# Closing layer normalisation: which engine runs it, and the semaphores between it and the output stores

A Trainium2 kernel in raw Bass, reviewed for correctness before it was run.

## The reference

~~~python
import numpy as np
import jax
import jax.numpy as jnp
def _softmax(x, axis=-1):
    return jax.nn.softmax(x, axis=axis)
def _gelu(x):
    return jax.nn.gelu(x, approximate=True)
def _silu(x):
    return jax.nn.silu(x)
def _sigmoid(x):
    return jax.nn.sigmoid(x)
def _layernorm(x, axis=-1, eps=1e-05):
    m = jnp.mean(x, axis=axis, keepdims=True)
    v = jnp.var(x, axis=axis, keepdims=True)
    return (x - m) / jnp.sqrt(v + eps)
def _scatter_add(tgt, idx, src, axis=0):
    return tgt.at[idx].add(src)
def _segment_sum(src, seg, n):
    return jax.ops.segment_sum(src, seg, n)
kernel_name = 'mk_adj_resnorm_d1_adj_r2_0a16bd'
def setup_inputs(seed: int=0):
    np.random.seed(seed)
    _w = jnp.asarray
    def _rec_inputs():
        import jax
        import jax.numpy as jnp
        _gk = jax.random.key(seed)
        x = -0.000929 + 1 * jax.random.normal(jax.random.fold_in(_gk, 1), (2048, 256), jnp.float32)
        _w = (1.0 + jnp.arange(2048, dtype=jnp.float32)) ** (-0.5)
        _w = _w / _w.mean()
        _pij = jnp.clip(0.000976562 * _w[:, None] * _w[None, :], 0.0, 1.0)
        _a = jax.random.uniform(jax.random.fold_in(_gk, 2), (2048, 2048)) < _pij
        _af = _a.astype(jnp.float32)
        _af = _af * jax.random.uniform(jax.random.fold_in(_gk, 3), (2048, 2048), jnp.float32, 0.05, 5.22011)
        adj = _af
        return (x, adj)
    x, adj = _rec_inputs()
    def _L0_gnn_setup():
        import jax, jax.numpy as jnp
        import numpy as np
        N = 1024
        HID = 256
        H = 8
        key = jax.random.key(seed)
        ks = jax.random.split(key, 8)
        x = jax.random.normal(ks[0], (N, HID), dtype=jnp.float32)
        sp = jax.random.normal(ks[1], (N, N), dtype=jnp.float32)
        zero_mask = jax.random.uniform(ks[2], (N, N)) < 0.2
        spatial_encoding = jnp.where(zero_mask, 0.0, sp)
        edge_encoding = jax.random.normal(ks[3], (N, N), dtype=jnp.float32)
        s = 1.0 / np.sqrt(HID)
        Wq = jax.random.normal(ks[4], (HID, HID * H), dtype=jnp.float32) * s
        Wk = jax.random.normal(ks[5], (HID, HID * H), dtype=jnp.float32) * s
        Wv = jax.random.normal(ks[6], (HID, HID * H), dtype=jnp.float32) * s
        Wout = jax.random.normal(ks[7], (HID * H, HID), dtype=jnp.float32) * (1.0 / np.sqrt(HID * H))
        return {'x': x, 'spatial_encoding': spatial_encoding, 'edge_encoding': edge_encoding, 'Wq': Wq, 'Wk': Wk, 'Wv': Wv, 'Wout': Wout}
    _L0_gnn_all = _L0_gnn_setup()
    _L0_gnn_in = {k: v for k, v in _L0_gnn_all.items() if k in ('Wq', 'Wk', 'Wv', 'Wout')}
    del _L0_gnn_all
    return {'x': x, 'adj': adj, 'L0_gnn_Wq': _L0_gnn_in['Wq'], 'L0_gnn_Wk': _L0_gnn_in['Wk'], 'L0_gnn_Wv': _L0_gnn_in['Wv'], 'L0_gnn_Wout': _L0_gnn_in['Wout']}
def reference(x, adj, L0_gnn_Wq, L0_gnn_Wk, L0_gnn_Wv, L0_gnn_Wout):
    import jax
    import jax.numpy as jnp
    def _L0_gnn_ref(x, spatial_encoding, edge_encoding, Wq, Wk, Wv, Wout):
        import jax, jax.numpy as jnp
        import numpy as np
        N = 1024
        HID = 256
        H = 8
        n, d = x.shape
        h = Wq.shape[1] // d
        scale = d ** (-0.5)
        q = (x @ Wq).reshape(h, n, d)
        k = (x @ Wk).reshape(h, n, d)
        v = (x @ Wv).reshape(h, n, d)
        a = jnp.einsum('hnd,hmd->hnm', q, k) * scale
        a = a + spatial_encoding + edge_encoding
        mask = spatial_encoding == 0.0
        a = jnp.where(mask, -1000000.0, a)
        a = jax.nn.softmax(a, axis=-1)
        a = jnp.where(mask, 0.0, a)
        out = jnp.einsum('hnm,hmd->hnd', a, v)
        out = out.transpose(1, 0, 2).reshape(n, h * d)
        return out @ Wout
    x = _layernorm(x + _L0_gnn_ref(x, adj, adj, L0_gnn_Wq, L0_gnn_Wk, L0_gnn_Wv, L0_gnn_Wout), axis=-1)
    return x
_drawn_inputs = setup_inputs
def setup_inputs(seed=0):
    import zlib
    import numpy as np
    out = dict(_drawn_inputs(seed))
    spreads = {}
    factors = {}
    for name, (base, spread) in spreads.items():
        noise = np.random.default_rng([zlib.crc32(name.encode()), seed]).standard_normal(out[name].shape)
        drawn = base * np.exp(spread * noise) if base else spread * noise
        out[name] = jnp.asarray(drawn.astype(out[name].dtype))
    for name, factor in factors.items():
        out[name] = (out[name] * factor).astype(out[name].dtype)
    return out
~~~

## The kernel before

This version passed the check below.

~~~python
from contextlib import ExitStack
import numpy as np
import concourse.bass as bass
from concourse import mybir
ALU = mybir.AluOpType
ACT = mybir.ActivationFunctionType
AX = mybir.AxisListType
F32 = mybir.dt.float32
F32R = mybir.dt.float32r
BF16 = mybir.dt.bfloat16
P = 128
HIDDEN = 256
HEADS = 8
N = 2048
ROWS = N // HEADS
BLOCKS = N // ROWS
KC = HIDDEN // P
TILES = N // P
GROUP = 4
GROUPS = TILES // GROUP
GN = GROUP * P
BANK = 512
CHUNKS = N // BANK
HALF = N // 2
HJ = HALF // BLOCKS
EPS = 1e-5
MASKED = -1.0e6
BIG = -(2.0 ** 100)
NONE = -1.0e38
Q_SCALE = HIDDEN ** -0.5 / 2
UNITS = ([("v", c) for c in range(BLOCKS)] + [("q", c) for c in range(2, BLOCKS)]
         + [("q", c) for c in range(2)] + [("k", c) for c in range(BLOCKS)])
NU = len(UNITS)
AHEAD = list(range(NU - BLOCKS - 2, NU))
RING = 6
RAW = 3
SPLIT = 2
BIAS = 4
PT = 3
MASKS = 4
NORMED = (range(TILES // 2), range(TILES // 2, TILES))
def schedule():
    units = iter(range(NU))
    def unit():
        return ("unit", next(units))
    steps = []
    for g in range(GROUPS):
        for n in range(GROUP * CHUNKS):
            steps.append(("score", g, n // CHUNKS, n % CHUNKS))
            if g == 0 and n in VALUES_AFTER:
                steps.append(unit())
        steps += [unit(), unit(), ("turn", g, 0), ("out", g - 1, 0), ("turn", g, 1), ("out", g - 1, 1)]
        for j in range(TILES):
            steps += [("turn", g, j + PT - 1)] if j + PT - 1 < TILES else []
            steps += [("wout",)] if g == j == 0 else []
            steps.append(("weigh", g, j))
            if g == GROUPS - 1 and j % 2 == 0:
                steps.append(unit())
        if g == GROUPS - 2:
            steps += [("x", kc) for kc in range(KC)]
    return steps
VALUES_AFTER = (1, 2, 4, 6, 8, 10, 12, 14)
HEAD = schedule()
START = [("x", kc) for kc in range(KC)] + [("unit", k) for k in AHEAD]
FIRST = [s for s in HEAD if s[:2] != ("out", -1)]
END = [("out", -1, b) for b in range(2)]
HANDED = ("score", "unit", "x", "out", "turn")
HALVED = ("unit", "x", "turn")
def bias_schedule():
    start, work = {}, {}
    def do(where, s, *what):
        where.setdefault(s, []).append(what)
    for half in range(2):
        for n, what in ((3, "mask"), (4, "count"), (7, "add")):
            do(start, START[n + 2 * half], what, 0, half)
        do(work, ("score", 0, 0, half), "mask", 1, half)
        do(work, ("score", 0, 0, half + 1), "count", 1, half)
        do(work, ("score", 0, 0, 2 + half), "add", 1, half)
        do(work, ("score", 0, 0, 2 + half), "mask", 2, half)
        do(work, ("score", 0, half, 3 - 3 * half), "count", 2, half)
        do(work, ("score", 0, 1, 2 * half), "mask", 3, half)
        do(work, ("score", 0, 1, 2 * half + 1), "count", 3, half)
    do(work, ("score", 0, 0, 3), "pass", 1)
    for g in range(GROUPS):
        for i in range(2):
            t = GROUP * g + i + 2
            do(work, ("score", g, i, CHUNKS - 1), "add", t, 0)
            do(work, ("score", g, i + 1, 1), "add", t, 1)
            do(work, ("score", g, i + 1, 1), "pass", t)
        if g:
            for half in range(2):
                do(work, ("score", g, 0, half), "mask", GROUP * g + 3, half)
                do(work, ("score", g, 0, half), "count", GROUP * g + 3, half)
        if g < GROUPS - 1:
            for i in range(2):
                t, j = GROUP * (g + 1) + i, 5 * i + 3
                for half in range(2):
                    do(work, ("turn", g, j + 2 * half), "mask", t, half)
                    do(work, ("turn", g, j + 2 * half), "count", t, half)
                    do(work, ("turn", g, j + 2 + 2 * half), "add", t, half)
                do(work, ("turn", g, j + 4), "pass", t)
            for half in range(2):
                do(work, ("turn", g, TILES - 3 + 2 * half), "mask", GROUP * (g + 1) + 2, half)
                do(work, ("turn", g, TILES - 3 + 2 * half), "count", GROUP * (g + 1) + 2, half)
    return start, work
def numbers(steps, kinds):
    return {s: n for n, s in enumerate([s for s in steps if s[0] in kinds])}
BANK_NO, START_BANK_NO, FIRST_BANK_NO = (numbers(steps, HANDED) for steps in (HEAD, START, FIRST))
HI_NO, START_HI_NO = numbers(HEAD, HALVED), numbers(START, HALVED)
BANKS, START_BANKS, FIRST_BANKS = len(BANK_NO), len(START_BANK_NO), len(FIRST_BANK_NO)
BEFORE_LOOP = START_BANKS + FIRST_BANKS
HIS, START_HIS = len(HI_NO), len(START_HI_NO)
START_UNITS = len(AHEAD)
START_BIAS, FIRST_BIAS = bias_schedule()
assert BANKS % RING == 0 and NU % RAW == 0 and NU % SPLIT == 0
def build(nc, x, adj, wq, wk, wv, wout, out):
    adj_rows = adj.rearrange("(s p c) m -> c s p m", p=P, c=BLOCKS)
    x_rows = x.rearrange("(s p c) d -> c p s d", p=P, c=BLOCKS)
    out_rows = out.rearrange("(s p c) d -> c p s d", p=P, c=BLOCKS)
    weights = {"q": wq, "k": wk, "v": wv}
    bias_kept = nc.dram_tensor("bias_kept", (TILES, P, N), F32, kind="Internal").ap()
    with ExitStack() as ctx:
        def sb(name, shape, dt=F32):
            return ctx.enter_context(nc.sbuf_tensor(name, shape, dt))
        def sem(name):
            return ctx.enter_context(nc.semaphore(name))
        kt = sb("kt", [P, 2, KC, N], F32R)
        vv = sb("vv", [P, 2, TILES, HIDDEN], F32R)
        qt = sb("qt", [P, 2, KC, GN], F32R)
        xt = sb("xt", [P, 2, KC, ROWS], F32R)
        pt = sb("pt", [P, PT, 2, GN], F32R)
        ot = sb("ot", [P, 2, KC, GN], F32R)
        w_split = sb("w_split", [P, SPLIT, 2, KC, HIDDEN], F32R)
        wout_split = sb("wout_split", [P, 2, KC, HIDDEN], F32R)
        w_raw = sb("w_raw", [P, RAW, KC, HIDDEN])
        wout_raw = sb("wout_raw", [P, KC, HIDDEN])
        x_raw = sb("x_raw", [P, ROWS // P, HIDDEN])
        bias = sb("bias", [P, BIAS, N])
        mask = sb("mask", [P, MASKS, HALF], BF16)
        probs = sb("probs", [P, GROUP, N])
        y = sb("y", [P, TILES, HIDDEN])
        ident = sb("ident", [P, P])
        maxima = sb("maxima", [P, CHUNKS])
        top = sb("top", [P, 1])
        shift = sb("shift", [P, GROUP])
        masked_sum = sb("masked_sum", [P, TILES, 2])
        unmasked = sb("unmasked", [P, 1])
        floor = sb("floor", [P, TILES])
        masked = sb("masked", [P, TILES])
        exp_sum = sb("exp_sum", [P, GROUP + 1])
        masked_arg = sb("masked_arg", [P, GROUP])
        masked_exp = sb("masked_exp", [P, GROUP])
        masked_part = sb("masked_part", [P, GROUP])
        denom = sb("denom", [P, GROUP])
        inv_denom = sb("inv_denom", [P, GROUP])
        stats = sb("stats", [P, TILES, 6])
        moments = sb("moments", [P, TILES, 2])
        var_eps = sb("var_eps", [P, TILES])
        std = sb("std", [P, TILES])
        inv_std = sb("inv_std", [P, TILES])
        ring = ctx.enter_context(nc.psum_tensor("ring", [P, RING, BANK], F32))
        ot_acc = ctx.enter_context(nc.psum_tensor("ot_acc", [P, KC, BANK], F32))
        y_loaded = sem("y_loaded")
        x_loaded = sem("x_loaded")
        wout_loaded = sem("wout_loaded")
        wout_hi_ready = sem("wout_hi_ready")
        wout_ready = sem("wout_ready")
        w_loaded = [sem(f"w_loaded{s}") for s in range(RAW)]
        start_loaded = [sem(f"start_loaded{n}") for n in range(START_UNITS)]
        w_hi_ready = sem("w_hi_ready")
        w_ready = sem("w_ready")
        adj_loaded = [sem(f"adj_loaded{s}") for s in range(4)]
        mask_ready = sem("mask_ready")
        mask_counted = sem("mask_counted")
        bias_ready = {"pool": sem("bias_ready_pool"), "dve": sem("bias_ready_dve")}
        bias_stored = [sem(f"bias_stored{s}") for s in range(2)]
        bias_loaded = [sem(f"bias_loaded{s}") for s in range(BIAS)]
        bias_used = sem("bias_used")
        ident_ready = sem("ident_ready")
        bank_full = sem("bank_full")
        bank_free = sem("bank_free")
        hi_ready = sem("hi_ready")
        shift_ready = sem("shift_ready")
        exp_ready = sem("exp_ready")
        masked_arg_ready = sem("masked_arg_ready")
        masked_exp_ready = sem("masked_exp_ready")
        ot_full = sem("ot_full")
        ot_hi_ready = sem("ot_hi_ready")
        ot_ready = sem("ot_ready")
        step = sem("step")
        first_step = sem("first_step")
        pool_step = sem("pool_step")
        dve_gate = sem("dve_gate")
        var_ready = sem("var_ready")
        std_ready = sem("std_ready")
        inv_std_ready = sem("inv_std_ready")
        out_ready = [sem("out_ready_pool"), sem("out_ready_dve")]
        stored = sem("stored")
        def is_first(h):
            return isinstance(h, int) and h == 0
        def is_end(h):
            return isinstance(h, int) and h == HEADS
        def bank_no(h, s):
            if h is None:
                return START_BANK_NO[s] + 1
            if is_first(h):
                return START_BANKS + FIRST_BANK_NO[s] + 1
            if is_end(h):
                return (HEADS - 1) * BANKS + BEFORE_LOOP + END.index(s) + 1
            return h * BANKS + (BEFORE_LOOP - BANKS + BANK_NO[s] + 1)
        def hi_no(h, s):
            return START_HI_NO[s] + 1 if h is None else h * HIS + (START_HIS + HI_NO[s] + 1)
        def unit_no(h, k):
            return AHEAD.index(k) + 1 if h is None else h * NU + (START_UNITS + k + 1)
        def unit_raw(h, k):
            if h is None:
                i, n = divmod(AHEAD.index(k), CHUNKS)
                return probs[:, i, n * BANK:(n + 1) * BANK].rearrange("p (k n) -> p k n", k=KC)
            return w_raw[:, k % RAW, :, :]
        def unit_split(h, k):
            if h is None:
                n = AHEAD.index(k) % BLOCKS
                return vv[:, :, KC * n:KC * (n + 1), :]
            return w_split[:, k % SPLIT, :, :, :]
        def unit_loaded(h, k):
            if h is None:
                return start_loaded[AHEAD.index(k)], 16
            return w_loaded[k % RAW], h * (NU // RAW * 16) + (k // RAW + 1) * 16
        def bank_of(h, s):
            if h is None or is_first(h) or is_end(h):
                return ring[:, (bank_no(h, s) - 1) % RING, :]
            return ring[:, (BEFORE_LOOP + BANK_NO[s]) % RING, :]
        def two(ap):
            return ap.rearrange("p (a b) -> p a b", a=2)
        def split_of(h, s):
            if s[0] == "x":
                return [xt[:, part, s[1], :] for part in range(2)], bank_of(h, s)[:, 0:ROWS], 1.0
            if s[0] == "turn":
                return [pt[:, s[2] % PT, part, :] for part in range(2)], bank_of(h, s), 1.0
            kind, c = UNITS[s[1]]
            if kind == "k":
                dst = [kt[:, part, :, c * ROWS:(c + 1) * ROWS] for part in range(2)]
            elif kind == "v":
                dst = [vv[:, part, 2 * c:2 * c + 2, :] for part in range(2)]
            else:
                dst = [qt[:, part, :, c % 2 * ROWS:(c % 2 + 1) * ROWS] for part in range(2)]
            return dst, two(bank_of(h, s)), Q_SCALE if kind == "q" else 1.0
        EXPS = GROUP + 1
        def tile_ends(s):
            return s[0] == "score" and s[3] == CHUNKS - 1
        def bias_slot(first, t):
            return bias[:, t % 2 if first else t % BIAS, :]
        def adj_slot(k):
            return bias[:, 2 + k % 4 // 2, k % 2 * HALF:(k % 2 + 1) * HALF]
        def maker(k):
            return "dve" if k % 2 or k < 4 else "pool"
        def wait_for_bias(eng, k):
            eng.wait_ge(bias_ready[maker(k)], sum(maker(n) == maker(k) for n in range(k + 1)))
        def add_bias(eng, k):
            t = k // 2
            eng.wait_ge(mask_counted, k + 1)
            if t >= 2:
                eng.wait_ge(bias_used, BIAS + t - 1)
                eng.wait_ge(bias_stored[t % 2], 16 * (t // 2))
            dst = bias_slot(True, t).rearrange("p (c i) -> p c i", c=BLOCKS)
            eng.tensor_tensor(dst[:, :, k % 2 * HJ:(k % 2 + 1) * HJ],
                              adj_slot(k).rearrange("p (i c) -> p c i", c=BLOCKS),
                              mask[:, k % MASKS, :].rearrange("p (i c) -> p c i", c=BLOCKS),
                              ALU.add).then_inc(bias_ready[maker(k)], 1)
        def normalise(eng, part, t):
            last = eng.tensor_scalar(y[:, t, :], y[:, t, :], moments[:, t, 0:1], inv_std[:, t:t + 1],
                                     ALU.subtract, ALU.mult)
            if t % 2:
                last.then_inc(out_ready[part], 1)
        block = ctx.enter_context(nc.Block())
        @block.sync
        def _(sp):
            def load_x(first_row):
                sp.dma_start(x_raw[:, :, :], x[bass.ds(first_row, ROWS), :].rearrange(
                    "(s p) d -> p s d", p=P)).then_inc(x_loaded, 16)
            def load_unit(h, k):
                kind, c = UNITS[k]
                if h is not None and not (is_first(h) and k < RAW):
                    sp.wait_ge(w_ready, unit_no(h, k))
                sp.dma_start(unit_raw(h, k), weights[kind].rearrange(
                    "(k p) n -> p k n", p=P)[:, :, c * HIDDEN:(c + 1) * HIDDEN]
                             ).then_inc(unit_loaded(h, k)[0], 16)
            def load_adj(k):
                if k >= 4:
                    wait_for_bias(sp, k - 4)
                sp.dma_start(adj_slot(k), adj_rows[k // 4, k // 2 % 2, :, k % 2 * HALF:(k % 2 + 1) * HALF]
                             ).then_inc(adj_loaded[k % 4], 16)
            def store_bias(t):
                for k in (2 * t, 2 * t + 1):
                    wait_for_bias(sp, k)
                sp.dma_start(bias_kept[t], bias_slot(True, t)).then_inc(bias_stored[t % 2], 16)
            def pass_bias(t):
                if t + 2 < TILES:
                    load_adj(2 * t + 4)
                    load_adj(2 * t + 5)
                store_bias(t)
            def load_bias(h, t):
                sp.wait_ge(bias_used, h * TILES + t + 1)
                sp.dma_start(bias_slot(False, t), bias_kept[t]).then_inc(bias_loaded[t % BIAS], 16)
            def begin(h):
                sp.wait_ge(bank_full, bank_no(None if is_first(h) else h - 1, ("x", KC - 1)))
                load_x(((h + 1) % HEADS) * ROWS)
                sp.wait_ge(wout_ready, h + 1)
                sp.dma_start(wout_raw[:, :, :], wout[bass.ds(h * HIDDEN, HIDDEN), :].rearrange(
                    "(k p) n -> p k n", p=P)).then_inc(wout_loaded, 16)
            def feed(h, s, first=False):
                if s[0] == "unit" and s[1] + RAW + SPLIT < NU:
                    load_unit(h, s[1] + RAW + SPLIT)
                if first:
                    for kind, t, *_ in FIRST_BIAS.get(s, ()):
                        if kind == "pass":
                            pass_bias(t)
                elif tile_ends(s) and GROUP * s[1] + s[2] + BIAS < TILES:
                    load_bias(h, GROUP * s[1] + s[2] + BIAS)
            last_scores = HEAD.index(("score", GROUPS - 1, GROUP - 1, CHUNKS - 1))
            before, behind = HEAD[:last_scores + 1], HEAD[last_scores + 1:]
            load_x(0)
            for n, k in enumerate(AHEAD):
                load_unit(None, k)
                if n in (1, 2, 3, 4):
                    load_adj(n - 1)
            for k in range(RAW):
                load_unit(0, k)
            pass_bias(0)
            for k in range(RAW, RAW + SPLIT):
                load_unit(0, k)
            begin(0)
            for s in before:
                feed(0, s, True)
                if s == ("score", 0, GROUP - 1, CHUNKS - 1):
                    for c in range(BLOCKS):
                        sp.dma_start(y[:, 2 * c:2 * c + 2, :], x_rows[c]).then_inc(y_loaded, 16)
            for s in range(2):
                sp.wait_ge(bias_stored[s], 16 * (TILES // 2))
            sp.wait_ge(bias_used, BIAS + TILES)
            with sp.Fori(1, HEADS) as h:
                coming = iter(range(BIAS))
                for s in behind:
                    feed(h - 1, s)
                    if s[0] == "turn" and s[2] < BIAS:
                        load_bias(h, next(coming))
                for k in range(RAW + SPLIT):
                    load_unit(h, k)
                begin(h)
                for s in before:
                    feed(h, s)
            for s in behind:
                feed(HEADS - 1, s)
            for c in range(BLOCKS):
                sp.wait_ge(out_ready[c // (BLOCKS // 2)], c % (BLOCKS // 2) + 1)
                sp.dma_start(out_rows[c], y[:, 2 * c:2 * c + 2, :]).then_inc(stored, 16)
            sp.wait_ge(stored, 16 * BLOCKS)
        @block.gpsimd
        def _(pool):
            def lo_unit(h, k):
                split = unit_split(h, k)
                pool.wait_ge(w_hi_ready, unit_no(h, k))
                nc.gpsimd.tensor_tensor(split[:, 1], unit_raw(h, k), split[:, 0].bitcast(F32), ALU.subtract
                                        ).then_inc(w_ready, 1)
            def head(h, first):
                for k in range(SPLIT):
                    lo_unit(h, k)
                for s in HEAD:
                    if s[0] == "unit" and s[1] + SPLIT < NU:
                        lo_unit(h, s[1] + SPLIT)
                    elif s[0] == "wout":
                        pool.wait_ge(wout_hi_ready, h + 1)
                        nc.gpsimd.tensor_tensor(wout_split[:, 1, :, :], wout_raw[:, :, :],
                                                wout_split[:, 0, :, :].bitcast(F32), ALU.subtract
                                                ).then_inc(wout_ready, 1)
                    if first:
                        for kind, t, *half in FIRST_BIAS.get(s, ()):
                            if kind == "add" and maker(2 * t + half[0]) == "pool":
                                add_bias(nc.gpsimd, 2 * t + half[0])
            nc.gpsimd.memset(ident[:, :], 0.0).then_inc(pool_step, 1)
            pool.wait_ge(pool_step, 1)
            nc.gpsimd.affine_select(out=ident[:, :], in_=ident[:, :], compare_op=ALU.not_equal, fill=1.0, base=0,
                                    pattern=[[-1, P]], channel_multiplier=1).then_inc(ident_ready, 1)
            pool.sem_inc(w_ready, RAW)
            pool.sem_inc(wout_ready, 1)
            for k in AHEAD:
                lo_unit(None, k)
            head(0, True)
            with pool.Fori(1, HEADS) as h:
                head(h, False)
            pool.wait_ge(inv_std_ready, 1)
            for t in NORMED[0]:
                normalise(nc.gpsimd, 0, t)
        @block.scalar
        def _(act):
            def hi_unit(h, k):
                act.wait_ge(*unit_loaded(h, k))
                nc.scalar.activation(unit_split(h, k)[:, 0], unit_raw(h, k), ACT.Copy).then_inc(w_hi_ready, 1)
            def hi_part(h, s):
                dst, src, factor = split_of(h, s)
                act.wait_ge(bank_full, bank_no(h, s))
                nc.scalar.activation(dst[0], src, ACT.Copy, scale=factor).then_inc(hi_ready, 1)
            def exponentials(i, cut, n):
                nc.scalar.activation(probs[:, i, cut], probs[:, i, cut], ACT.Exp, bias=shift[:, i:i + 1],
                                     scale=2.0, accum_out=exp_sum[:, n:n + 1]).then_inc(exp_ready, 1)
            def before_turn(n):
                return any(s[0] == "turn" and s[2] == 0 for s in HEAD[n + 1:n + 3])
            def count(work):
                for kind, t, *half in work:
                    if kind == "count":
                        k = 2 * t + half[0]
                        act.wait_ge(mask_ready, k + 1)
                        nc.scalar.activation(mask[:, k % MASKS, :], mask[:, k % MASKS, :], ACT.Copy,
                                             accum_out=masked_sum[:, t, k % 2:k % 2 + 1]).then_inc(mask_counted, 1)
            def head(h, first):
                for k in range(SPLIT):
                    hi_unit(h, k)
                put_off = []
                for n, s in enumerate(HEAD):
                    if s[0] == "unit" and s[1] + SPLIT < NU:
                        if before_turn(n):
                            put_off.append(s[1] + SPLIT)
                        else:
                            act.wait_ge(bank_full, bank_no(h, s))
                            hi_unit(h, s[1] + SPLIT)
                    if s[0] in HALVED:
                        hi_part(h, s)
                    if s[0] == "turn" and s[2] == 1:
                        for k in put_off:
                            hi_unit(h, k)
                        put_off = []
                    if s[0] == "turn" and s[2] == 2:
                        exponentials(GROUP - 1, slice(HALF, N), GROUP)
                        act.wait_ge(masked_arg_ready, h * GROUPS + s[1] + 1)
                        nc.scalar.activation(masked_exp[:, :], masked_arg[:, :], ACT.Exp
                                             ).then_inc(masked_exp_ready, 1)
                    elif s[0] == "wout":
                        act.wait_ge(wout_loaded, h * 16 + 16)
                        nc.scalar.activation(wout_split[:, 0, :, :], wout_raw[:, :, :], ACT.Copy
                                             ).then_inc(wout_hi_ready, 1)
                    elif tile_ends(s):
                        g, i = s[1], s[2]
                        t = GROUP * g + i
                        act.wait_ge(shift_ready, h * TILES + t + 1)
                        exponentials(i, slice(0, N if i < GROUP - 1 else HALF), i)
                    elif s[0] == "weigh" and s[2] == TILES - 1:
                        for dc in range(KC):
                            act.wait_ge(ot_full, h * (GROUPS * KC) + s[1] * KC + dc + 1)
                            nc.scalar.activation(ot[:, 0, dc, :], ot_acc[:, dc, :], ACT.Copy
                                                 ).then_inc(ot_hi_ready, 1)
                    if first:
                        count(FIRST_BIAS.get(s, ()))
            units = iter(AHEAD)
            hi_unit(None, next(units))
            for s in START:
                hi_part(None, s)
                for k in (next(units, None),):
                    if k is not None:
                        hi_unit(None, k)
                count(START_BIAS.get(s, ()))
            head(0, True)
            with act.Fori(1, HEADS) as h:
                head(h, False)
            for part, tiles in enumerate(NORMED):
                cut = slice(tiles[0], tiles[-1] + 1)
                act.wait_ge(var_ready, part + 1)
                nc.scalar.activation(std[:, cut], var_eps[:, cut], ACT.Sqrt).then_inc(std_ready, 1)
        @block.tensor
        def _(pe):
            def product(dst, lhs, rhs, first, last):
                nc.tensor.matmul(dst, lhs(1), rhs(0), start=first, stop=False)
                nc.tensor.matmul(dst, lhs(0), rhs(1), start=False, stop=False)
                return nc.tensor.matmul(dst, lhs(0), rhs(0), start=False, stop=last)
            def turn_x(bank, kc):
                for n in range(ROWS // P):
                    last = nc.tensor.transpose(bank[:, n * P:(n + 1) * P], x_raw[:, n, kc * P:(kc + 1) * P],
                                               ident[:, :])
                return last
            def project(h, bank, k):
                pe.wait_ge(w_ready, unit_no(h, k) + RAW)
                w = unit_split(h, k)
                for b in range(2):
                    cut = slice(b * P, (b + 1) * P)
                    for kc in range(KC):
                        def of_x(part, cols=slice(0, ROWS)):
                            return xt[:, part, kc, cols]
                        def of_w(part, cols=slice(0, HIDDEN)):
                            return w[:, part, kc, cols]
                        if UNITS[k][0] == "v":
                            last = product(two(bank)[:, b, :], lambda n: of_x(n, cut), of_w, kc == 0, kc == KC - 1)
                        else:
                            last = product(two(bank)[:, b, :], lambda n: of_w(n, cut), of_x, kc == 0, kc == KC - 1)
                return last
            def score(h, first, bank, g, i, m):
                if g and i == m == 0:
                    pe.wait_ge(bank_free, bank_no(h, ("unit", UNITS.index(("q", 2 * g + 1)))) + RING)
                if not g and not i:
                    keys = UNITS.index(("k", (m + 1) * BANK // ROWS - 1))
                    pe.wait_ge(bank_free, bank_no(None if first else h - 1, ("unit", keys)) + RING)
                for dc in range(KC):
                    last = product(bank, lambda n: qt[:, n, dc, i * P:(i + 1) * P],
                                   lambda n: kt[:, n, dc, m * BANK:(m + 1) * BANK], dc == 0, dc == KC - 1)
                return last
            def out_product(h, bank, g, b):
                if b == 0:
                    pe.wait_ge(ot_ready, h * (GROUPS * KC) + (g + 1) * KC)
                    pe.wait_ge(wout_ready, h + (2 if g >= 0 else 1))
                for n in range(2):
                    cut = slice((2 * b + n) * P, (2 * b + n + 1) * P)
                    for dc in range(KC):
                        last = product(two(bank)[:, n, :], lambda part: ot[:, part, dc, cut],
                                       lambda part: wout_split[:, part, dc, :], dc == 0, dc == KC - 1)
                return last
            def turn_probs(h, bank, g, j):
                for i in range(GROUP):
                    if j == 0 or (j == TILES // 2 and i == GROUP - 1):
                        pe.wait_ge(exp_ready, h * (GROUPS * EXPS) + (EXPS * g + i + 1 + (j > 0)))
                    last = nc.tensor.transpose(bank[:, i * P:(i + 1) * P], probs[:, i, j * P:(j + 1) * P],
                                               ident[:, :])
                return last
            def weigh(h, g, j):
                pe.wait_ge(bank_free, bank_no(h, ("turn", g, j)) + RING)
                for dc in range(KC):
                    last = product(ot_acc[:, dc, :], lambda n: vv[:, n, j, dc * P:(dc + 1) * P],
                                   lambda n: pt[:, j % PT, n, :], j == 0, j == TILES - 1)
                    if j == TILES - 1:
                        last.then_inc(ot_full, 1)
            def run(h, steps, first=True):
                for s in steps:
                    if s[0] in HANDED:
                        bank = bank_of(h, s)
                        pe.wait_ge(bank_free, bank_no(h, s))
                    if s[0] == "x":
                        if s[1] == 0:
                            pe.wait_ge(x_loaded, 16 if h is None else h * 16 + 32)
                        turn_x(bank, s[1]).then_inc(bank_full, 1)
                    elif s[0] == "unit":
                        if s[1] == AHEAD[0]:
                            pe.wait_ge(bank_free, bank_no(h, ("x", KC - 1)) + RING)
                        project(h, bank, s[1]).then_inc(bank_full, 1)
                    elif s[0] == "score":
                        score(h, first, bank, *s[1:]).then_inc(bank_full, 1)
                    elif s[0] == "out":
                        out_product(h, bank, *s[1:]).then_inc(bank_full, 1)
                    elif s[0] == "turn":
                        turn_probs(h, bank, *s[1:]).then_inc(bank_full, 1)
                    elif s[0] == "weigh":
                        weigh(h, *s[1:])
            pe.wait_ge(ident_ready, 1)
            run(None, START)
            run(0, FIRST)
            with pe.Fori(1, HEADS) as h:
                run(h, HEAD, False)
            run(HEADS, END)
        @block.vector
        def _(dve):
            GROUP_STEPS = 4
            STEPS = GROUPS * GROUP_STEPS
            made = [0]
            def own(ins):
                made[0] += 1
                ins.then_inc(first_step, 1)
                dve.wait_ge(first_step, made[0])
            def lo_part(h, s):
                dst, src, factor = split_of(h, s)
                dve.wait_ge(hi_ready, hi_no(h, s))
                nc.vector.scalar_tensor_tensor(out=dst[1], in0=src, scalar=factor, in1=dst[0].bitcast(F32),
                                               op0=ALU.mult, op1=ALU.subtract).then_inc(bank_free, 1)
            def make_bias(work):
                for kind, t, *half in work:
                    if kind in ("pass", "count"):
                        continue
                    k = 2 * t + half[0]
                    if kind == "mask":
                        dve.wait_ge(adj_loaded[k % 4], (k // 4 + 1) * 16)
                        if k >= MASKS:
                            wait_for_bias(dve, k - MASKS)
                        nc.vector.tensor_scalar(mask[:, k % MASKS, :], adj_slot(k), 0.0, BIG, ALU.is_equal,
                                                ALU.mult).then_inc(mask_ready, 1)
                    elif maker(k) == "dve":
                        add_bias(nc.vector, k)
            def find_floor(t):
                dve.wait_ge(mask_counted, 2 * t + 2)
                own(nc.vector.tensor_scalar(unmasked[:, :], masked_sum[:, t, 0:1], masked_sum[:, t, 1:2], 0.0,
                                            ALU.add, ALU.is_equal))
                own(nc.vector.tensor_scalar(floor[:, t:t + 1], unmasked[:, :], NONE, MASKED / 2, ALU.mult, ALU.min))
            def bias_scores(h, first, s):
                g, i, m = s[1:]
                t = GROUP * g + i
                if m == 0:
                    if first:
                        find_floor(t)
                        for k in (2 * t, 2 * t + 1):
                            wait_for_bias(dve, k)
                    else:
                        dve.wait_ge(bias_loaded[t % BIAS], h * (TILES // BIAS * 16)
                                    + (t // BIAS + 1 - TILES // BIAS) * 16)
                dve.wait_ge(bank_full, bank_no(h, s))
                dve.sem_inc(dve_gate, 1)
                cut = slice(m * BANK, (m + 1) * BANK)
                nc.vector.tensor_tensor_reduce(probs[:, i, cut], bank_of(h, s), bias_slot(first, t)[:, cut],
                                               1.0, floor[:, t:t + 1], ALU.add, ALU.max, maxima[:, m:m + 1]
                                               ).then_inc(bank_free, 1)
                if m < CHUNKS - 1:
                    return
                dve.wait_ge(bank_free, bank_no(h, s) + RING)
                nc.vector.tensor_reduce(top[:, :], maxima[:, :], AX.X, ALU.max).then_inc(bias_used, 1)
                dve.wait_ge(bias_used, h * TILES + (t + 1 + BIAS))
                nc.vector.tensor_scalar(shift[:, i:i + 1], top[:, :], -2.0, None, ALU.mult).then_inc(shift_ready, 1)
                if i == GROUP - 1:
                    dve.wait_ge(shift_ready, h * TILES + GROUP * (g + 1))
                    nc.vector.tensor_scalar(masked_arg[:, :], shift[:, :], MASKED, 0.0, ALU.add, ALU.min
                                            ).then_inc(masked_arg_ready, 1)
            def invert_denominators(h, first, g):
                tiles = slice(GROUP * g, GROUP * (g + 1))
                if first:
                    own(nc.vector.tensor_tensor(masked[:, tiles], masked_sum[:, tiles, 0], masked_sum[:, tiles, 1],
                                                ALU.add))
                    own(nc.vector.tensor_scalar(masked[:, tiles], masked[:, tiles], 1.0 / BIG, None, ALU.mult))
                dve.wait_ge(masked_exp_ready, h * GROUPS + g + 1)
                nc.vector.tensor_tensor(masked_part[:, :], masked[:, tiles], masked_exp[:, :], ALU.mult
                                        ).then_inc(step, 1)
                dve.wait_ge(step, h * STEPS + g * GROUP_STEPS + 1)
                dve.wait_ge(exp_ready, h * (GROUPS * EXPS) + EXPS * (g + 1))
                nc.vector.tensor_tensor(denom[:, :], masked_part[:, :], exp_sum[:, 0:GROUP], ALU.add
                                        ).then_inc(step, 1)
                dve.wait_ge(step, h * STEPS + (g * GROUP_STEPS + 2))
                nc.vector.tensor_tensor(denom[:, GROUP - 1:GROUP], denom[:, GROUP - 1:GROUP],
                                        exp_sum[:, GROUP:GROUP + 1], ALU.add).then_inc(step, 1)
                dve.wait_ge(step, h * STEPS + (g * GROUP_STEPS + 3))
                nc.vector.reciprocal(inv_denom[:, :], denom[:, :]).then_inc(step, 1)
            def add_output(h, s):
                g, b = s[1:]
                dve.wait_ge(step, h * STEPS + (g + 1) * GROUP_STEPS)
                dve.wait_ge(bank_full, bank_no(h, s))
                for n in range(2):
                    i = 2 * b + n
                    rows = y[:, GROUP * (g % GROUPS) + i, :]
                    last = nc.vector.scalar_tensor_tensor(
                        out=rows, in0=two(bank_of(h, s))[:, n, :], scalar=inv_denom[:, i:i + 1], in1=rows,
                        op0=ALU.mult, op1=ALU.add)
                last.then_inc(bank_free, 1)
            def split_output(h, g):
                for dc in range(KC):
                    dve.wait_ge(ot_hi_ready, h * (GROUPS * KC) + g * KC + dc + 1)
                    nc.vector.scalar_tensor_tensor(out=ot[:, 1, dc, :], in0=ot_acc[:, dc, :], scalar=1.0,
                                                   in1=ot[:, 0, dc, :].bitcast(F32), op0=ALU.mult,
                                                   op1=ALU.subtract).then_inc(ot_ready, 1)
            def head(h, first):
                for s in FIRST if first else HEAD:
                    if s[0] in HALVED:
                        lo_part(h, s)
                    elif s[0] == "score":
                        bias_scores(h, first, s)
                    elif s[0] == "out":
                        if first and s == ("out", 0, 0):
                            dve.wait_ge(y_loaded, 16 * BLOCKS)
                        add_output(h, s)
                    elif s[0] == "weigh" and s[2] == TILES - 1:
                        invert_denominators(h, first, s[1])
                        split_output(h, s[1])
                    if first:
                        make_bias(FIRST_BIAS.get(s, ()))
            dve.sem_inc(bank_free, RING)
            dve.sem_inc(bias_used, BIAS)
            for s in START:
                lo_part(None, s)
                make_bias(START_BIAS.get(s, ()))
            head(0, True)
            with dve.Fori(1, HEADS) as h:
                head(h, False)
            done = [HEADS * STEPS]
            def normed(ins):
                done[0] += 1
                ins.then_inc(step, 1)
            def invert_std(part):
                cut = slice(NORMED[part][0], NORMED[part][-1] + 1)
                dve.wait_ge(std_ready, part + 1)
                nc.vector.reciprocal(inv_std[:, cut], std[:, cut]).then_inc(inv_std_ready, 1)
            for part, tiles in enumerate(NORMED):
                if part:
                    for n, s in enumerate(END):
                        add_output(HEADS, s)
                        if n == 0:
                            invert_std(0)
                dve.wait_ge(bank_free, bank_no(HEADS, END[-1]) + RING if part
                            else bank_no(HEADS, END[0]) - 1 + RING)
                for t in tiles:
                    normed(nc.vector.bn_stats(stats[:, t, :], y[:, t, :]))
                dve.wait_ge(step, done[0])
                for t in tiles:
                    normed(nc.vector.bn_aggr(moments[:, t, :], stats[:, t, :]))
                dve.wait_ge(step, done[0])
                cut = slice(tiles[0], tiles[-1] + 1)
                nc.vector.tensor_scalar(var_eps[:, cut], moments[:, cut, 1], EPS, None, ALU.add
                                        ).then_inc(var_ready, 1)
            invert_std(1)
            dve.wait_ge(inv_std_ready, 2)
            for t in NORMED[1]:
                normalise(nc.vector, 1, t)
def kernel(x, adj, L0_gnn_Wq, L0_gnn_Wk, L0_gnn_Wv, L0_gnn_Wout):
    import concourse.bacc as bacc
    from concourse.bass_utils import run_bass_kernel_spmd
    nc = bacc.Bacc("TRN2", target_bir_lowering=False, num_devices=1)
    arrays = {"x": x, "adj": adj, "wq": L0_gnn_Wq, "wk": L0_gnn_Wk, "wv": L0_gnn_Wv, "wout": L0_gnn_Wout}
    arrays = {name: np.ascontiguousarray(a) for name, a in arrays.items()}
    aps = [nc.dram_tensor(name, a.shape, mybir.dt.from_np(a.dtype), kind="ExternalInput").ap()
           for name, a in arrays.items()]
    out = nc.dram_tensor("out", (N, HIDDEN), F32, kind="ExternalOutput").ap()
    build(nc, *aps, out)
    return run_bass_kernel_spmd(nc, [arrays], core_ids=[0]).results[0]["out"]
~~~

## The change

The final scaling and shifting of the layer norm is run entirely on the Vector engine instead of giving the first eight row tiles to GpSimd. A local `normalise(part)` waits for the square root, takes the reciprocal, and scales and shifts eight tiles of `y` in place. The first half is normalised between the last two output additions, the second half at the end. One `out_ready` semaphore, raised once for each pair of tiles, replaces the per-engine pair and `inv_std_ready`, and the sync engine stores block `c` once it reaches `c + 1`.

~~~diff
--- before.py
+++ after.py
@@ -192,10 +192,9 @@
         pool_step = sem("pool_step")
         dve_gate = sem("dve_gate")
         var_ready = sem("var_ready")
         std_ready = sem("std_ready")
-        inv_std_ready = sem("inv_std_ready")
-        out_ready = [sem("out_ready_pool"), sem("out_ready_dve")]
+        out_ready = sem("out_ready")
         stored = sem("stored")
         def is_first(h):
             return isinstance(h, int) and h == 0
         def is_end(h):
@@ -266,13 +265,8 @@
             eng.tensor_tensor(dst[:, :, k % 2 * HJ:(k % 2 + 1) * HJ],
                               adj_slot(k).rearrange("p (i c) -> p c i", c=BLOCKS),
                               mask[:, k % MASKS, :].rearrange("p (i c) -> p c i", c=BLOCKS),
                               ALU.add).then_inc(bias_ready[maker(k)], 1)
-        def normalise(eng, part, t):
-            last = eng.tensor_scalar(y[:, t, :], y[:, t, :], moments[:, t, 0:1], inv_std[:, t:t + 1],
-                                     ALU.subtract, ALU.mult)
-            if t % 2:
-                last.then_inc(out_ready[part], 1)
         block = ctx.enter_context(nc.Block())
         @block.sync
         def _(sp):
             def load_x(first_row):
@@ -351,9 +345,9 @@
                     feed(h, s)
             for s in behind:
                 feed(HEADS - 1, s)
             for c in range(BLOCKS):
-                sp.wait_ge(out_ready[c // (BLOCKS // 2)], c % (BLOCKS // 2) + 1)
+                sp.wait_ge(out_ready, c + 1)
                 sp.dma_start(out_rows[c], y[:, 2 * c:2 * c + 2, :]).then_inc(stored, 16)
             sp.wait_ge(stored, 16 * BLOCKS)
         @block.gpsimd
         def _(pool):
@@ -387,11 +381,8 @@
                 lo_unit(None, k)
             head(0, True)
             with pool.Fori(1, HEADS) as h:
                 head(h, False)
-            pool.wait_ge(inv_std_ready, 1)
-            for t in NORMED[0]:
-                normalise(nc.gpsimd, 0, t)
         @block.scalar
         def _(act):
             def hi_unit(h, k):
                 act.wait_ge(*unit_loaded(h, k))
@@ -672,18 +663,24 @@
             done = [HEADS * STEPS]
             def normed(ins):
                 done[0] += 1
                 ins.then_inc(step, 1)
-            def invert_std(part):
-                cut = slice(NORMED[part][0], NORMED[part][-1] + 1)
+            def normalise(part):
+                tiles = NORMED[part]
+                cut = slice(tiles[0], tiles[-1] + 1)
                 dve.wait_ge(std_ready, part + 1)
-                nc.vector.reciprocal(inv_std[:, cut], std[:, cut]).then_inc(inv_std_ready, 1)
+                normed(nc.vector.reciprocal(inv_std[:, cut], std[:, cut]))
+                dve.wait_ge(step, done[0])
+                for t in tiles:
+                    last = nc.vector.tensor_scalar(y[:, t, :], y[:, t, :], moments[:, t, 0:1], inv_std[:, t:t + 1],
+                                                   ALU.subtract, ALU.mult)
+                    if t % 2:
+                        last.then_inc(out_ready, 1)
             for part, tiles in enumerate(NORMED):
                 if part:
-                    for n, s in enumerate(END):
-                        add_output(HEADS, s)
-                        if n == 0:
-                            invert_std(0)
+                    add_output(HEADS, END[0])
+                    normalise(0)
+                    add_output(HEADS, END[1])
                 dve.wait_ge(bank_free, bank_no(HEADS, END[-1]) + RING if part
                             else bank_no(HEADS, END[0]) - 1 + RING)
                 for t in tiles:
                     normed(nc.vector.bn_stats(stats[:, t, :], y[:, t, :]))
@@ -693,12 +690,9 @@
                 dve.wait_ge(step, done[0])
                 cut = slice(tiles[0], tiles[-1] + 1)
                 nc.vector.tensor_scalar(var_eps[:, cut], moments[:, cut, 1], EPS, None, ALU.add
                                         ).then_inc(var_ready, 1)
-            invert_std(1)
-            dve.wait_ge(inv_std_ready, 2)
-            for t in NORMED[1]:
-                normalise(nc.vector, 1, t)
+            normalise(1)
 def kernel(x, adj, L0_gnn_Wq, L0_gnn_Wk, L0_gnn_Wv, L0_gnn_Wout):
     import concourse.bacc as bacc
     from concourse.bass_utils import run_bass_kernel_spmd
     nc = bacc.Bacc("TRN2", target_bir_lowering=False, num_devices=1)
~~~

## The check

The check is the build for the chip, then a run in the instruction-level simulator with its race detector on. The run must end, and the outputs must be finite and agree with the reference within bounds. The ways it can end:

A. it passes
B. a data race: two accesses to the same memory (SBUF, PSUM or DRAM) that nothing orders, a PSUM bank conflict among them
C. a semaphore race: a wait that different increments can meet, or an increment or clear that is not ordered with a wait and can change what the wait sees
D. deadlock or hang: instructions wait on each other for ever, whether the build finds the cycle, the simulator stops, or the run times out
E. NaN or inf turns up in an output or on the way
F. wrong values: finite, but they differ from the reference by more than the check allows
G. a read of memory that was never written or still holds another tile's data, or an access out of bounds
H. the build refuses the kernel: no space, an operand or instruction that the hardware rules do not allow, or a check of the builder such as low-precision accumulation
I. the chip stops the program with an error

## The review, before the run

Only the tail after the head loop changes. The attention pipeline, its ring banks and its loop counts are as in the version that passed.

**`inv_std`, reciprocal to its scalar-operand use.** This is the riskiest spot, because both instructions now run on Vector. The Trainium skill's VectorE page warns that a `[P,1]` scalar operand read straight after its producer is stale unless a semaphore separates them. Here `normed(nc.vector.reciprocal(...))` raises `step`, and `dve.wait_ge(step, done[0])` follows before the first `tensor_scalar`.

The numbers agree:
- `done` starts at HEADS*STEPS = 8*16 = 128, which is what the eight heads leave in `step`.
- Part 0 goes to 136 after `bn_stats`, 144 after `bn_aggr` and 145 after the reciprocal.
- Part 1 goes to 153, 161 and 162.

Only Vector raises `step` and only Vector waits on it. Each wait on `done[0]` asks for the full count of increments issued so far, so no other increment can meet it early. `add_output(HEADS, END[1])` asks for 128 when the value is already 145, so it passes at once. Its `inv_denom` was complete at 128.

**`moments`.** `bn_aggr` writes it, and the wait on `done[0]` before `var_eps` orders it ahead of `normalise`. Column 0 is the mean, as before.

**`std`.** ACT writes it after `var_ready >= part + 1`, and Vector reads it after `std_ready >= part + 1`. Vector raises `var_ready` to 1 before it reaches `normalise(0)`, and to 2 before `normalise(1)`. There is no circular wait. The two halves use disjoint columns.

**`y`.** `normalise(0)` writes tiles 0–7. Their last additions are covered by the wait on `bank_no(HEADS, END[0]) - 1 + RING`, and their `bn_stats` reads by the `step` waits. The END additions have g = -1, so they touch rows 12 and 13, then 14 and 15, which lie outside the first half. Part 1 statistics wait for `bank_no(HEADS, END[-1]) + RING`, which covers both END additions. The in-place scaling of each tile is independent of the other tiles.

**`out_ready`.** Increments come at t = 1, 3, 5, 7 and then 9, 11, 13, 15, all from Vector in program order, eight in total. The sync engine waits for `c + 1` with c = 0..7 and stores tiles 2c and 2c+1. The c-th wait can therefore be met only by the increment after tile 2c+1. The even tile carries no increment and relies on in-order Vector completion. The earlier version used the same pattern for its Vector half and passed. Stores of early blocks overlap Vector work on tiles 8–15, whose bytes are disjoint.

**PSUM and the ring.** Both END products are still released through `bank_free`. `END[1]` is merely consumed later, after eight more `tensor_scalar` instructions. PE has no later work that needs that bank, and `add_output` still waits for `bank_full`, so PE and Vector do not meet in a bank.

**GpSimd.** It ends after its loop. Nothing else waited on its final work: its only tail signals were the old `out_ready[0]` increments, and that semaphore is gone.

**Names and build.** No reference to `inv_std_ready`, `invert_std` or the old three-argument `normalise` remains. `tiles` and `cut` inside the new function are local, so the outer loop over `NORMED` keeps its own `tiles`. Two semaphores fewer are allocated. The `tensor_scalar` operands and ops are the ones Vector already ran for the second half, and all operands start at partition 0.

**Numerics.** The formula, EPS and dtypes are unchanged; only the engine differs for tiles 0–7.

The place that deserves the least trust is the reciprocal followed by per-partition use on the same engine. The explicit `step` wait closes it. Next is the single increment per tile pair, closed by in-order completion on one engine.

Chances: A 95%, B 1.5%, C 1%, D 1%, E 0.2%, F 0.5%, G 0.2%, H 0.5%, I 0.1%.

Forecast: A

## The result

The version passed the check.

## Why

The change replaces an engine-to-engine handover with work on one queue. It had to restore by hand the orders that the removed semaphores gave.

**Reciprocal before its use.** Vector writes `inv_std` and then reads it as a scalar operand. The order is `normed(nc.vector.reciprocal(inv_std[:, cut], std[:, cut]))` followed by `dve.wait_ge(step, done[0])`. `step` stands at 8 × 16 = 128 after the heads. For part 0, eight `bn_stats` make 136, eight `bn_aggr` 144, and the reciprocal 145, which is the value waited for. Part 1 goes 153, 161, 162. Raising `step` on the reciprocal without going through `normed` would leave `done[0]` at 144. The wait would then already be met and would order nothing (not run).

**One counter for the stores.** `sp.wait_ge(out_ready, c + 1)` names a tile pair because the increments come from one engine in program order: t = 1, 3, …, 15 give 1 to 8. Merging the two old semaphores while GpSimd still normalised the first half would have let increments of either engine meet the same wait (not run). Moving the work to Vector is what makes the merge sound.

**`y` in place.** `normalise(0)` writes tiles 0–7. The first-half wait is `bank_no(HEADS, END[0]) - 1 + RING` = 1306 + 6 = 1312, so every release before the END pair has been counted. The statistics that read those tiles are complete at 136. The END additions use g = -1, hence rows 12–13 and 14–15. They share no bytes with the first half or with its stores. The second-half statistics wait for 1314, after both END additions.

**Square root.** Vector raises `var_ready` in the part-0 pass of the loop over `NORMED`. Its first wait on `std_ready` is in `normalise(0)`, during the part-1 pass. ACT stands past its head loop at `act.wait_ge(var_ready, part + 1)`, and for the first square root needs nothing later from Vector. Calling `normalise(0)` ahead of the `var_eps` instruction would have made Vector wait for ACT and ACT for Vector (not run).

**Ring.** `add_output(HEADS, END[1])` now comes after eight normalising instructions. It still waits for `bank_full` and releases through `bank_free`. PE has no step after END, so the delay does not hold PE up.

**GpSimd.** Its tail gave only increments of the old `out_ready[0]`, and the sole waiter on those was rewritten.

The pass shows that the simulator found no race, no hang and no value out of bounds. It does not show which wait is strictly needed, since no run with one left out is shown. It does not settle whether the change is faster. The even tile of each pair has no increment of its own. The Vector half of the earlier version did the same and passed.

## On a chip

The simulator pass does not measure timing on a chip, nor whether the even tile's write has landed when the odd tile's increment lets the store begin; that rests on in-order completion on Vector, and no chip run is shown. For the reciprocal, the Trainium skill's "VectorE: DVE Perf Modes" page reports stale `[P,1]` scalar operands between consecutive Vector instructions with no semaphore between them, and the code has that semaphore wait.

## The review in hindsight

The forecast was right. The deciding step was following `inv_std` from writer to reader on one engine and working out `step` with numbers: 144 before the reciprocal, 145 after it, and 145 waited for. That turned a general doubt about same-queue order into a closed case.

Two further steps carried weight. The review checked that all eight `out_ready` increments come "all from Vector in program order", which is the condition for merging the semaphores. It also resolved g = -1 to rows 12–15, which clears the overlap of `normalise(0)` and the early stores with the END additions.

No real flaw shows. The review gave the `bank_free` waits by name without their values; they come to 1312 and 1314 and agree with it.

## What to carry to other kernels

When work moves from one engine to another, list every order the removed semaphores gave and find the line that now gives each one. A producer and consumer that end up on the same Vector queue still need a wait or an explicit drain between them: the Trainium skill's "VectorE: DVE Perf Modes" page says the pipeline drain after every op does not make a read-after-write safe. When semaphores are merged into one counter and a wait asks for less than the total, check that the increments come in one fixed order, as here from one engine in program order, and that an instruction added to a counted semaphore is also counted on the waiting side.
